# A change to a kernel

A Trainium2 kernel in Tile for eight cores. Each change is traced through the code before it is run; then its result is given, and at the end why.

## The inputs

From the reference program:

~~~python
kernel_name = 'mk_seq_preln_d1_jaxref_r8_57d99f'
~~~

The reference program's inputs, by name, type and shape, before any split over the cores:

~~~text
L0_attn_x: bfloat16 [16, 512, 128]
L0_attn_wq_w: bfloat16 [128, 128]
L0_attn_wq_b: bfloat16 [128]
L0_attn_wk_w: bfloat16 [128, 128]
L0_attn_wk_b: bfloat16 [128]
L0_attn_wv_w: bfloat16 [128, 128]
L0_attn_wv_b: bfloat16 [128]
L0_attn_wo_w: bfloat16 [128, 128]
L0_attn_wo_b: bfloat16 [128]
L0_ffn_w_gate: bfloat16 [352, 128]
L0_ffn_w_up: bfloat16 [352, 128]
L0_ffn_w_down: bfloat16 [128, 352]
~~~

## The kernel

This version passes the check below.

~~~python
import concourse.tile as tile
import concourse.bass as bass
from concourse import mybir
F32, F16, BF16 = mybir.dt.float32, mybir.dt.float16, mybir.dt.bfloat16
A = mybir.AluOpType
AF = mybir.ActivationFunctionType
AX = mybir.AxisListType
CORES = ("core_a", "core_b", "hbm")
ONE_DOWN = 1.0 - 2.0**-12
ONES16 = 0.007826805114746094
def input_shard_spec():
    return {
        "L0_attn_x": (CORES, None, None),
        "L0_ffn_w_gate": (CORES, None),
        "L0_ffn_w_up": (CORES, None),
        "L0_ffn_w_down": (("core_a", "core_b"), "hbm"),
    }
PLAN = """
st03/V st00/V st01/V wqt/T st02/V st13/V ag0/V lcc/P wqe/S wvt/T st11/V lcw/P wkt/T bkf/P rl0/S xt0/T st12/V lch/P
wke/S xn03/P xn01/V wve/S xn00/V xe0/S xn02/V st10/V lcv/P xnT0/T ag1/V xnTe0/V rl1/S bqs/V xn13/P xn12/V pq0/T xn11/V
xn10/V pk0/T qe00/V v0/T ke00/S xnT1/T w1a/V ve0/S w1b/V L00/T w1c/V xnTe1/S w1d/V L01/T bvf/P m00/V ent/P qe01/S pq1/T
bob/P m01/V ke01/S L02/T wo/T qe10/S L03/T m02/V pk1/T woe/S m03/V qe11/S L11/T ke11/S m11/V R0/T L10/T r0/S woc/T
L12/T m10/V woh/S ke10/S X00/T m12/V L13/T X01/T e00/S v1/T m13/V L22/T e01/S X03/T m22/V R1/T e03/S X02/T L20/T r1/V
e02/S L23/T wol/V X11/T m20/V Ew/S X10/T e11/S O0/T m23/V e10/S L21/T i0/V X13/T m21/V X12/T e13/S L32/T n0/V e12/S
R2/T m32/V L31/T r2/S O1/T m31/V ve1/S X21/T i1/V L33/T n1/V e21/S X22/T m33/V oT0/T e22/S L30/T oTe0/V X23/T X20/T
m30/V e23/S px0/T e20/S R3/T px1/T sq0/S r3/V va0/V X32/T sq1/S xc0/V rs0/P X33/T qw/V e32/S O2/T e33/S X30/T sd0/V
am0/V mw/P va1/V e30/S X31/T i2/V xc1/V rs1/P wt/T sx0/V e31/S iv0/V am1/V we/S xv0/P O3/T sd1/V n2/S sx1/V ws/P iv1/V
xt1/T E0/S i3/V xv1/P n3/V cl0/V E1/S xe1/V oT1/T t0/P tbl/S oTe1/V q0/P cl1/V px2/T t1/V xq0/P q1/V xq1/V wc/P xT0/T
sq2/S Ap1/T xTe0/V xT1/T Ag0/T Au0/T xc2/S Ag1/T va2/V xTe1/V rs2/P As0/S am2/V Ap0/T Ax0/S Au1/T Bg1/T As1/S sd2/V
Ah0/P Bu1/T sx2/V Bs1/S iv2/V Bg0/T Ah1/V Bs0/S xv2/P Aam/V Bx1/S Bu0/T Bh1/P E2/S Ash/V Aiv/V Bx0/S cl2/V Axv/P t2/V
q2/V xq2/V Bh0/P AE/S xT2/T Acl/V Bam/V At/P xTe2/S Cg1/T Bsh/V Cu1/T Biv/V Cs1/S Cg0/T Bxv/P Cu0/T Aq/V Cs0/S Dg0/T
Ch1/V Ds0/S Eg0/T Ch0/V Du0/T Am1/P BE/S Cam/V Eu0/T Am0/P Dx0/S AT1/T Bcl/V Dp0/T Es0/S Csh/V Dh0/P Ep0/T Civ/V Ahe1/S
Bt/V AT0/T Cxv/P Ad1/T Ahe0/S Bq/V Ay1/S Ex0/S Ad0/T Bm1/V Bp1/T G01/P CE/S Bm0/P Dam/V BT1/T Ay0/V Dsh/V Eh0/P Bhe1/V
Bp0/T Div/V BT0/T Ct/V Bd1/T G00/P Dxv/P Bhe0/S Ccl/V By1/S Bd0/T Eam/V G11/P Cp0/T Cq/V By0/S DE/S G10/P Cp1/T Esh/V
Cm0/P Eiv/V Dcl/V Exv/V Cm1/P Dt/V CT0/T EE/S Che0/V Dq/V CT1/T Et/V Dm0/P Cd0/T Che1/S Ecl/V Eq/V Cy0/S DT0/T G20/P
Em0/V Cd1/T Dhe0/V Cy1/V ET0/T G21/P Dd0/T Ehe0/S Dy0/S Ed0/T G30/P Ey0/S G31/P"""
def kernel(tc, ins, outs):
    nc = tc.nc
    x_in = ins["L0_attn_x"]
    out = outs[0]
    V, S, G, T = nc.vector, nc.scalar, nc.gpsimd, nc.tensor
    from contextlib import ExitStack
    ctx = ExitStack()
    with ctx:
        cst = ctx.enter_context(tc.sbuf_pool(name="cst", bufs=1))
        wk = ctx.enter_context(tc.sbuf_pool(name="wk", bufs=3))
        wk8 = ctx.enter_context(tc.sbuf_pool(name="wk8", bufs=8))
        ps = ctx.enter_context(tc.psum_pool(name="ps", bufs=2))
        ps1 = ctx.enter_context(tc.psum_pool(name="ps1", bufs=1))
        def pt(tag, shape, dt, name):
            return (ps1 if tag in ("m", "t") else ps).tile(shape, dt, name=name, tag=tag)
        x_sb = cst.tile([128, 2, 4, 128], BF16, name="x_sb")
        w_sb = {n: cst.tile([128, 128], BF16, name=n + "_sb") for n in ("wq", "wk", "wv", "wo")}
        bq = cst.tile([128, 1], BF16, name="bq")
        bk = cst.tile([128, 1], BF16, name="bk")
        bo = cst.tile([128, 1], BF16, name="bo")
        bv = cst.tile([128, 1], BF16, name="bv")
        zz = cst.tile([128, 512], F16, name="zz")
        V.memset(zz[:].bitcast(F32), 0.0)
        wf = cst.tile([128, 176], BF16, name="wf")
        V.memset(wf[:], 0.0)
        def load_x(b, eng):
            eng.dma_start(out=x_sb[:, b], in_=x_in[b].rearrange("(p t) f -> p t f", t=4))
        def load_b(t, n, eng):
            with nc.allow_non_contiguous_dma(reason="small bias"):
                eng.dma_start(out=t[:], in_=ins[f"L0_attn_{n}_b"][:].rearrange("(d o) -> d o", o=1))
        load_x(0, nc.sync)
        load_x(1, nc.scalar)
        nc.sync.dma_start(out=w_sb["wq"][:], in_=ins["L0_attn_wq_w"][:, :])
        nc.scalar.dma_start(out=w_sb["wk"][:], in_=ins["L0_attn_wk_w"][:, :])
        load_b(bk, "wk", nc.scalar)
        load_b(bq, "wq", nc.sync)
        nc.sync.dma_start(out=w_sb["wv"][:], in_=ins["L0_attn_wv_w"][:, :])
        nc.sync.dma_start(out=wf[0:44, 0:128], in_=ins["L0_ffn_w_gate"][:, :])
        nc.sync.dma_start(out=wf[44:88, 0:128], in_=ins["L0_ffn_w_up"][:, :])
        nc.sync.dma_start(out=wf[96:128, :], in_=ins["L0_ffn_w_down"][:, :])
        nc.sync.dma_start(out=w_sb["wo"][:], in_=ins["L0_attn_wo_w"][:, :])
        load_b(bv, "wv", nc.sync)
        load_b(bo, "wo", nc.sync)
        idb = cst.tile([128, 128], BF16, name="idb")
        idh = cst.tile([128, 128], F16, name="idh")
        cen = cst.tile([128, 128], BF16, name="cen")
        mhalf = cst.tile([128, 8], F32, name="mhalf")
        qT = cst.tile([128, 2, 2, 512], F16, name="qT")
        kT = cst.tile([128, 2, 2, 512], F16, name="kT")
        va = cst.tile([128, 2, 4, 2, 65], F16, name="va")
        mcz = cst.tile([128, 4, 4, 128], F16, name="mcz")
        hq = cst.tile([128, 8, 384], BF16, name="hq")
        wfq = cst.tile([128, 192], F16, name="wfq")
        bqs = cst.tile([128, 1], F32, name="bqs")
        bkf = cst.tile([128, 1], F32, name="bkf")
        bvf = cst.tile([128, 1], F32, name="bvf")
        bob = cst.tile([128, 128], BF16, name="bob")
        xn = cst.tile([128, 2, 4, 128], F16, name="xn")
        st = cst.tile([128, 8, 6], F32, name="st")
        mv = cst.tile([128, 8, 2], F32, name="mv")
        rs1 = cst.tile([128, 8], F32, name="rs1")
        wT = {}
        state = {}
        qw = {}
        def warm(n, tag="m"):
            p = pt(tag, [128, 512], F32, "pwarm")
            for _ in range(n):
                T.matmul(p[:], lhsT=zz[:, 0:128], rhs=zz[:], start=True, stop=True)
        xT = cst.tile([128, 2, 512], BF16, name="xT")
        xnT = cst.tile([128, 2, 512], F16, name="xnT")
        def q_evac(b, h, on_dve=False):
            hs = slice(h * 64, h * 64 + 64)
            if on_dve:
                V.tensor_scalar(out=qT[0:64, b, h, :], in0=state["q", b][hs, :], scalar1=0.125, scalar2=bqs[hs, :], op0=A.mult, op1=A.add)
            else:
                S.activation(out=qT[0:64, b, h, :], in_=state["q", b][hs, :], func=AF.Identity, scale=0.125, bias=bqs[hs, :])
        def k_evac(b, h, on_dve=False):
            hs = slice(h * 64, h * 64 + 64)
            if on_dve:
                V.tensor_scalar(out=kT[0:64, b, h, :], in0=state["k", b][hs, :], scalar1=bkf[hs, :], scalar2=None, op0=A.add)
            else:
                S.activation(out=kT[0:64, b, h, :], in_=state["k", b][hs, :], func=AF.Identity, bias=bkf[hs, :])
        ops = []
        fns = {}
        def op(name, eng, dur, deps, fn, alloc=None, uses=(), lag=0.0, rel=0.0):
            ops.append((name, eng, dur, deps, alloc, uses, lag, rel))
            fns[name] = fn
        ENG = {"V": V, "P": G, "S": S}
        def ecopy(e, out, in_):
            if e == "S":
                S.copy(out=out, in_=in_)
            else:
                ENG[e].tensor_copy(out=out, in_=in_)
        def ebias(e, out, in_, bias):
            if e == "S":
                S.activation(out=out, in_=in_, func=AF.Identity, bias=bias)
            else:
                V.tensor_scalar(out=out, in0=in_, scalar1=bias, scalar2=None, op0=A.add)
        state2 = {}
        K = state2
        op("lcv", "P", 0.07, [], lambda e: G.memset(va[:, :, :, :, 64:65], 1.0))
        op("lcw", "P", 0.04, [], lambda e: G.memset(wfq[:, 176:192], 0.0))
        def f(e):
            G.memset(cen[:], -1.0 / 128)
            G.affine_select(out=cen[:], in_=cen[:], compare_op=A.not_equal, fill=127.0 / 128, base=0, pattern=[[-1, 128]], channel_multiplier=1)
        op("lcc", "P", 0.5, [], f)
        op("lch", "P", 0.24, [], lambda e: G.memset(hq[:].rearrange("p i (c j) -> p i c j", c=2)[:, :, :, 176:192], 0.0))
        for n in ("wq", "wk", "wv"):
            def f(e, n=n):
                K[n] = p = pt("t" if n == "wv" else "o", [128, 128], BF16, "p_wt")
                T.transpose(p[:], w_sb[n][:], idb[:])
            op(n + "t", "T", 0.11, [], f, alloc="t" if n == "wv" else "o", rel={"wq": 11.75, "wk": 12.1, "wv": 12.6}[n])
            wT[n] = cst.tile([128, 128], BF16, name=n + "T")
            op(n + "e", ("S", "V"), (0.16, 0.13), [n + "t"], lambda e, n=n: ecopy(e, wT[n][:], K[n][:]), uses=[n + "t"])
        op("bqs", "V", 0.07, [], lambda e: V.tensor_scalar(out=bqs[:], in0=bq[:], scalar1=0.125, scalar2=None, op0=A.mult), rel=13.0)
        op("bkf", ("V", "P"), (0.07, 0.1), [], lambda e: ecopy(e, bkf[:], bk[:]), rel=12.6)
        for b in range(2):
            rel = (11.15, 11.65)[b]
            for t in range(4):
                op(f"st{b}{t}", "V", 0.20, [], lambda e, i=b * 4 + t, b=b, t=t: V.bn_stats(out=st[:, i, :], in_=x_sb[:, b, t, :]), rel=rel)
            def f(e, b=b):
                for i in range(b * 4, b * 4 + 4):
                    V.bn_aggr(out=mv[:, i, :], in_=st[:, i, :])
                V.tensor_scalar(out=rs1[:, b * 4:b * 4 + 4], in0=mv[:, b * 4:b * 4 + 4, 1], scalar1=1e-5, scalar2=None, op0=A.add)
            op(f"ag{b}", "V", 0.43, [f"st{b}{t}" for t in range(4)], f)
            def f(e, b=b):
                r = rs1[:, b * 4:b * 4 + 4]
                if e == "S":
                    S.activation(out=r, in_=r, func=AF.Ln)
                    S.activation(out=r, in_=r, func=AF.Exp, scale=-0.5)
                else:
                    G.tensor_tensor(out=r, in0=r, in1=mhalf[:, 0:4], op=A.pow)
            op(f"rl{b}", ("S", "P"), (0.4, 0.98), [f"ag{b}"], f)
            for t in range(4):
                def f(e, b=b, t=t):
                    i = b * 4 + t
                    ENG[e].tensor_scalar(out=xn[:, b, t, :], in0=x_sb[:, b, t, :], scalar1=mv[:, i, 0:1], scalar2=rs1[:, i:i + 1],
                                         op0=A.subtract, op1=A.mult)
                op(f"xn{b}{t}", ("V", "P"), (0.22, 0.76), [f"rl{b}"], f)
            def f(e, b=b):
                K["xnT", b] = p = pt("m", [128, 4, 128], F16, "p_xnT")
                for t in range(4):
                    T.transpose(p[:, t, :], xn[:, b, t, :], idh[:])
            op(f"xnT{b}", "T", (0.43, 0.26)[b], [f"xn{b}{t}" for t in range(4)], f, alloc="m")
            op(f"xnTe{b}", ("V", "S"), (0.33, 0.48), [f"xnT{b}"], lambda e, b=b: ecopy(e, xnT[:, b, :], K["xnT", b][:].rearrange("p t f -> p (t f)")), uses=[f"xnT{b}"])
            tag = "Xo"[b]
            for n in ("q", "k"):
                def f(e, b=b, n=n, tag=tag):
                    state[n, b] = p = pt(tag, [128, 512], F32, "p_" + n)
                    T.matmul(p[:], lhsT=wT["w" + n][:], rhs=xnT[:, b, :], start=True, stop=True)
                op(f"p{n}{b}", "T", (0.43, 0.26)[b], [f"xnTe{b}", f"w{n}e"], f, alloc=tag)
            for h in range(2):
                op(f"qe{b}{h}", ("S", "V"), (0.57, 0.66), [f"pq{b}", "bqs"], lambda e, b=b, h=h: q_evac(b, h, e == "V"), uses=[f"pq{b}"])
                op(f"ke{b}{h}", ("S", "V"), (0.57, 0.66), [f"pk{b}", "bkf"], lambda e, b=b, h=h: k_evac(b, h, e == "V"), uses=[f"pk{b}"])
            def f(e, b=b):
                K["xT", b] = p = pt("X", [128, 4, 128], BF16, "p_xT")
                for t in range(4):
                    T.transpose(p[:, t, :], x_sb[:, b, t, :], idb[:])
            op(f"xt{b}", "T", (0.43, 0.26)[b], [], f, alloc="X", rel=rel + 0.2)
            op(f"xe{b}", ("V", "S"), (0.33, 0.48), [f"xt{b}"], lambda e, b=b: ecopy(e, xT[:, b, :], K["xT", b][:].rearrange("p t f -> p (t f)")), uses=[f"xt{b}"])
        for b in range(2):
            def f(e, b=b):
                K["v", b] = pv = pt("t", [128, 4, 2, 64], F32, "p_v")
                for t in range(4):
                    T.matmul(pv[:, t].rearrange("p h d -> p (h d)"), lhsT=xnT[:, b, t * 128:(t + 1) * 128], rhs=wT["wv"][:], start=True, stop=True)
            op(f"v{b}", "T", 0.27, [f"xnTe{b}", "wve"], f, alloc="t")
            op(f"ve{b}", ("S", "V"), (0.48, 0.60), [f"v{b}"], lambda e, b=b: ecopy(e, va[:, b, :, :, 0:64], K["v", b][:]), uses=[f"v{b}"])
        op("bvf", ("V", "P"), (0.07, 0.1), [], lambda e: ecopy(e, bvf[:], bv[:]), rel=17.5)
        op("bob", ("V", "P"), (0.14, 0.25), [], lambda e: ecopy(e, bob[:], bo[:].broadcast_to([128, 128])), rel=18.0)
        pieces = [("A", 0, (0, 1)), ("B", 0, (2, 3)), ("C", 1, (0, 1)), ("DE", 1, (2, 3))]
        ya = [cst.tile([128, 8, 128 * len(ts)], BF16, name=f"ya{i}") for i, (_, b, ts) in enumerate(pieces)]
        cc_box = []
        stack = ExitStack()
        wr = cst.tile([128, 8, 184], F16, name="wr")
        wsend = cst.tile([128, 184], F16, name="wsend")
        wdC = cst.tile([128, 4, 32], F16, name="wdC")
        wv3 = wf[:].rearrange("p (b k) -> p b k", k=16)
        def f(e):
            qw["am"] = am = wk.tile([128, 11, 1], F32, name="amw")
            V.tensor_reduce(out=am[:, :, 0], in_=wv3, axis=AX.X, op=A.max, apply_absolute_value=True)
        op("w1a", "V", 0.25, [], f, rel=16.0)
        def f(e):
            qw["s"] = s_ = wk.tile([128, 11, 1], F32, name="sw")
            V.tensor_scalar(out=s_[:], in0=qw["am"][:], scalar1=1.0 / 6, scalar2=1e-12, op0=A.mult, op1=A.max)
        op("w1b", "V", 0.07, ["w1a"], f)
        def f(e):
            qw["iv"] = iv = wk.tile([128, 11, 1], F32, name="ivw")
            V.reciprocal(out=iv[:], in_=qw["s"][:])
        op("w1c", "V", 0.14, ["w1b"], f)
        def f(e):
            qw["xv"] = xv = wk.tile([128, 176], F32, name="xvw")
            V.scalar_tensor_tensor(out=xv[:].rearrange("p (b k) -> p b k", k=16), in0=wv3, scalar=ONE_DOWN,
                                   in1=qw["iv"][:].broadcast_to([128, 11, 16]), op0=A.mult, op1=A.mult)
        op("w1d", "V", 0.25, ["w1c"], f)
        def f(e):
            K["Ew"] = E = wk.tile([128, 176], BF16, name="Ew")
            S.activation(out=E[:], in_=qw["xv"][:], func=AF.Abs, scale=512.0)
        op("Ew", "S", 0.24, ["w1d"], f)
        def f(e):
            E, q = K["Ew"], wk.tile([128, 176], BF16, name="qw")
            V.tensor_scalar(out=E[:], in0=E[:], scalar1=640.0, scalar2=None, op0=A.max)
            t = wk.tile([128, 176], F16, name="tw")
            V.tensor_tensor(out=t[:], in0=qw["xv"][:], in1=E[:], op=A.add)
            V.tensor_tensor(out=q[:], in0=t[:], in1=E[:], op=A.subtract)
            K["qw"] = q
        op("qw", "V", 0.75, ["Ew"], f)
        op("mw", ("P", "V"), (0.43, 0.25), ["qw", "lcw"], lambda e: ENG[e].tensor_tensor(
            out=wfq[:, 0:176].rearrange("p (b k) -> p b k", k=16), in0=K["qw"][:].rearrange("p (b k) -> p b k", k=16),
            in1=qw["s"][:].broadcast_to([128, 11, 16]), op=A.mult))
        def f(e):
            K["w"] = p = pt("t", [128, 3, 128], F16, "p_w")
            T.transpose(p[:, 0, :], wfq[:, 0:128], idh[:])
            T.transpose(p[0:64, 1, :], wfq[:, 128:192], idh[:])
            T.transpose(p[64:128, 1, :], wfq[:, 0:64], idh[:])
            T.transpose(p[:, 2, :], wfq[:, 64:192], idh[:])
        op("wt", "T", 0.41, ["mw"], f, alloc="t")
        def f(e):
            p = K["w"]
            ecopy(e, wsend[:, 0:88], p[:, 0, 0:88])
            ecopy(e, wsend[:, 88:184].rearrange("p (a n) -> p a n", a=3), p[:, :, 96:128])
        op("we", ("V", "S"), (0.23, 0.30), ["wt"], f, uses=["wt"])
        def f(e):
            cc_box.append(stack.enter_context(tc.collective(replica_groups=[list(range(8))], shared_outs=[t[:] for t in ya] + [wr[:]], sems=2 * len(pieces) + 1)))
        op("ent", "P", 0.3, [], f, rel=12.5)
        def f(e):
            cc = cc_box[0]
            cc.remote_dma_broadcast_einops(wr[:], wsend[:], remote_sem=cc.sems[-1], repeat="R p f -> S p R f")
            cc.wait_inc(cc.sems[-1], 16, acquire=[wr[:]])
        op("ws", "P", 0.1, ["we", "ent"], f, lag=1.8)
        def f(e):
            G.tensor_copy(out=wdC[0:64], in_=wr[0:64, 0::2, 120:152])
            G.tensor_copy(out=wdC[64:128], in_=wr[64:128, 1::2, 120:152])
        op("wc", "P", 0.46, ["ws"], f)
        def f(e):
            K["wo"] = p = pt("t", [128, 128], BF16, "p_wt")
            T.transpose(p[:], w_sb["wo"][:], idb[:])
        op("wo", "T", 0.1, [], f, alloc="t", rel=17.5)
        woT = cst.tile([128, 128], BF16, name="woT")
        wT["wo"] = woT
        op("woe", "S", 0.16, ["wo"], lambda e: S.copy(out=woT[:], in_=K["wo"][:]), uses=["wo"])
        woh = cst.tile([128, 128], F16, name="woh")
        wol = cst.tile([128, 128], F16, name="wol")
        def f(e):
            K["woc"] = p = pt("o", [128, 128], F32, "p_woc")
            T.matmul(p[:], lhsT=w_sb["wo"][:], rhs=cen[:], start=True, stop=True)
        op("woc", "T", 0.1, ["lcc"], f, alloc="o", rel=17.5)
        op("woh", "S", 0.16, ["woc"], lambda e: S.copy(out=woh[:], in_=K["woc"][:]), uses=["woc"])
        op("wol", "V", 0.2, ["woh"], lambda e: V.tensor_tensor(out=wol[:], in0=K["woc"][:], in1=woh[:], op=A.subtract), uses=["woc"])
        on = cst.tile([128, 2, 4, 128], F16, name="on")
        for u in range(4):
            b, h = divmod(u, 2)
            src = [f"qe{b}{h}", f"ke{b}{h}"]
            for t in range(4):
                def f(e, u=u, b=b, h=h, t=t):
                    K["L", u, t] = pl = pt("L", [128, 512], F32, "pl")
                    T.matmul(pl[:], lhsT=qT[:, b, h, t * 128:(t + 1) * 128], rhs=kT[:, b, h, :], start=True, stop=True)
                op(f"L{u}{t}", "T", 0.26, src, f, alloc="L")
                op(f"m{u}{t}", "V", 0.60, [f"L{u}{t}"], lambda e, u=u, t=t: V.tensor_reduce(
                    out=mcz[:, u, t, 64:65], in_=K["L", u, t][:], axis=AX.X, op=A.max, negate=True), uses=[f"L{u}{t}"])
            def f(e, u=u):
                K["R", u] = pr = pt("m", [128, 512], F16, "p_mr")
                for t in range(4):
                    T.transpose(pr[:, t * 128:(t + 1) * 128], mcz[:, u, t, :], idh[:])
            op(f"R{u}", "T", 0.26, [f"m{u}{t}" for t in range(4)], f, alloc="m")
            op(f"r{u}", ("V", "S"), (0.33, 0.48), [f"R{u}"], lambda e, u=u, b=b, h=h: ecopy(e, qT[64:65, b, h, :], K["R", u][64:65, :]), uses=[f"R{u}"])
            ex = cst.tile([128, 4, 512], F16, name=f"ex{u}")
            for t in range(4):
                def f(e, u=u, b=b, h=h, t=t):
                    K["X", u, t] = pe = pt("X", [128, 512], F32, "pe")
                    T.matmul(pe[:], lhsT=kT[:, b, h, t * 128:(t + 1) * 128], rhs=qT[:, b, h, :], start=True, stop=True)
                op(f"X{u}{t}", "T", 0.26, [f"r{u}"], f, alloc="X")
                op(f"e{u}{t}", "S", 0.48, [f"X{u}{t}"], lambda e, u=u, t=t, ex=ex: S.activation(
                    out=ex[:, t, :], in_=K["X", u, t][:], func=AF.Exp), uses=[f"X{u}{t}"])
            def f(e, u=u, b=b, h=h, ex=ex):
                K["O", u] = po = pt("o", [128, 4, 65], F32, "p_o")
                for t in range(4):
                    for j in range(4):
                        T.matmul(po[:, t, :], lhsT=ex[:, j, t * 128:(t + 1) * 128], rhs=va[:, b, j, h, :], start=(j == 0), stop=(j == 3))
            op(f"O{u}", "T", 0.53, [f"e{u}{t}" for t in range(4)] + [f"ve{b}", "lcv"], f, alloc="o")
            def f(e, u=u):
                K["ri", u] = ri = wk.tile([128, 4, 1], F32, name="ri")
                V.reciprocal(out=ri[:], in_=K["O", u][:, :, 64:65])
            op(f"i{u}", "V", 0.09, [f"O{u}"], f, uses=[f"O{u}"])
            def f(e, u=u, b=b, h=h):
                if e == "S":
                    for t in range(4):
                        S.activation(out=on[:, b, t, h * 64:h * 64 + 64], in_=K["O", u][:, t, 0:64], func=AF.Copy, scale=K["ri", u][:, t, :])
                else:
                    V.tensor_tensor(out=on[:, b, :, h * 64:h * 64 + 64], in0=K["O", u][:, :, 0:64], in1=K["ri", u][:].broadcast_to([128, 4, 64]), op=A.mult)
            op(f"n{u}", ("V", "S"), (0.34, 0.52), [f"i{u}"], f, uses=[f"O{u}"])
        onT = cst.tile([128, 2, 512], F16, name="onT")
        xqT = cst.tile([128, 2, 512], F16, name="xqT")
        y = cst.tile([128, 2, 4, 128], BF16, name="y")
        for b in range(2):
            def f(e, b=b):
                K["oT", b] = p = pt("t", [128, 4, 128], F16, "p_onT")
                for t in range(4):
                    T.transpose(p[:, t, :], on[:, b, t, :], idh[:])
            op(f"oT{b}", "T", 0.27, [f"n{2 * b}", f"n{2 * b + 1}"], f, alloc="t")
            op(f"oTe{b}", ("S", "V"), (0.57, 0.39), [f"oT{b}", "bvf"], lambda e, b=b: ebias(
                e, onT[:, b, :], K["oT", b][:].rearrange("p t f -> p (t f)"), bvf[:]), uses=[f"oT{b}"])
        XP = [(0, (0, 1)), (0, (2, 3)), (1, (0, 1, 2, 3))]
        piece = {}
        for i, (b, ts) in enumerate(XP):
            n = len(ts)
            W = 128 * n
            for t in ts:
                piece[b, t] = i
            def tl(w, dt, nm, i=i, n=n):
                return wk.tile([128, w], dt, name=f"{nm}_{n}")
            def f(e, i=i, b=b, ts=ts, n=n):
                K["px", i] = px = pt("o", [128, n, 128], F32, "p_x1")
                for j, t in enumerate(ts):
                    ts_ = slice(t * 128, (t + 1) * 128)
                    T.matmul(px[:, j, :], lhsT=xT[:, b, ts_], rhs=cen[:], start=True, stop=False)
                    T.matmul(px[:, j, :], lhsT=bob[:], rhs=cen[:], start=False, stop=False)
                    T.matmul(px[:, j, :], lhsT=onT[:, b, ts_], rhs=wol[:], start=False, stop=False)
                    T.matmul(px[:, j, :], lhsT=onT[:, b, ts_], rhs=woh[:], start=False, stop=True)
            op(f"px{i}", "T", 0.27 * n, [f"oTe{b}", f"xe{b}", "woh", "wol", "bob", "lcc"], f, alloc="o")
            def f(e, i=i, W=W, tl=tl):
                K["xc", i] = xc = tl(W, F32, "xc")
                ecopy(e, xc[:], K["px", i][:].rearrange("p t f -> p (t f)"))
            op(f"xc{i}", ("S", "V"), (0.07 + 0.105 * n, 0.065 + 0.133 * n), [f"px{i}"], f, uses=[f"px{i}"])
            def f(e, i=i, W=W, n=n, tl=tl):
                K["ss", i] = ss = tl(n, F32, "ss")
                junk = tl(W, F16, "junk")
                for j in range(n):
                    S.activation(out=junk[:, j * 128:(j + 1) * 128], in_=K["px", i][:, j, :], func=AF.Square, accum_out=ss[:, j:j + 1])
            op(f"sq{i}", "S", 0.25 * n, [f"px{i}"], f, uses=[f"px{i}"])
            def f(e, i=i, n=n, tl=tl):
                K["va", i] = va2 = tl(n, F32, "va2")
                V.tensor_scalar(out=va2[:], in0=K["ss", i][:], scalar1=1.0 / 128, scalar2=1e-5, op0=A.mult, op1=A.add)
            op(f"va{i}", "V", 0.07, [f"sq{i}"], f)
            def f(e, i=i, n=n, tl=tl):
                va2 = K["va", i]
                K["rs", i] = rs2 = tl(n, F32, "rs2")
                if e == "S":
                    S.activation(out=rs2[:], in_=va2[:], func=AF.Ln)
                    S.activation(out=rs2[:], in_=rs2[:], func=AF.Exp, scale=-0.5)
                else:
                    G.tensor_tensor(out=rs2[:], in0=va2[:], in1=mhalf[:, 0:n], op=A.pow)
            if b == 0:
                op(f"rs{i}", ("S", "P"), (0.4, 0.98), [f"va{i}"], f)
            else:
                op(f"rs{i}", "P", 0.98, [f"va{i}"], f)
            def f(e, i=i, n=n, tl=tl):
                K["am", i] = am = tl(8 * n, F32, "amx")
                V.tensor_reduce(out=am[:], in_=K["xc", i][:].rearrange("p (b k) -> p b k", k=16), axis=AX.X, op=A.max, apply_absolute_value=True)
            op(f"am{i}", "V", 0.065 + 0.134 * n, [f"xc{i}"], f)
            def f(e, i=i, n=n, tl=tl):
                K["sd", i] = sd = tl(n, F32, "sd")
                V.scalar_tensor_tensor(out=sd[:], in0=K["va", i][:], scalar=1e-12, in1=K["rs", i][:], op0=A.mult, op1=A.mult)
            op(f"sd{i}", "V", 0.07, [f"rs{i}"], f)
            def f(e, i=i, n=n, tl=tl):
                K["s", i] = s_ = tl(8 * n, F32, "sx")
                V.scalar_tensor_tensor(out=s_[:].rearrange("p (t b) -> p t b", b=8), in0=K["am", i][:].rearrange("p (t b) -> p t b", b=8), scalar=1.0 / 6,
                                       in1=K["sd", i][:].rearrange("p (t o) -> p t o", o=1).broadcast_to([128, n, 8]), op0=A.mult, op1=A.max)
            op(f"sx{i}", "V", 0.1, [f"sd{i}", f"am{i}"], f)
            def f(e, i=i, n=n, tl=tl):
                K["iv", i] = iv = tl(8 * n, F32, "ivx")
                V.reciprocal(out=iv[:], in_=K["s", i][:])
            op(f"iv{i}", "V", 0.07 + 0.05 * n, [f"sx{i}"], f)
            def f(e, i=i, n=n, W=W, tl=tl):
                K["xv", i] = xv = tl(W, F32, "xvx")
                ENG[e].tensor_tensor(out=xv[:].rearrange("p (b k) -> p b k", k=16), in0=K["xc", i][:].rearrange("p (b k) -> p b k", k=16),
                                     in1=K["iv", i][:].rearrange("p (b o) -> p b o", o=1).broadcast_to([128, 8 * n, 16]), op=A.mult)
            op(f"xv{i}", ("V", "P"), (0.065 + 0.134 * n, 0.04 + 0.24 * n), [f"iv{i}"], f)
            def f(e, i=i, W=W, tl=tl):
                K["E", i] = E = tl(W, BF16, "Ex")
                S.activation(out=E[:], in_=K["xv", i][:], func=AF.Abs, scale=512.0)
            op(f"E{i}", "S", 0.09 + 0.107 * n, [f"xv{i}"], f)
            op(f"cl{i}", "V", 0.065 + 0.034 * n, [f"E{i}"], lambda e, i=i: V.tensor_scalar(out=K["E", i][:], in0=K["E", i][:], scalar1=640.0, scalar2=None, op0=A.max))
            def f(e, i=i, W=W, tl=tl):
                K["t", i] = t_ = tl(W, F16, "tx")
                if e == "V":
                    V.scalar_tensor_tensor(out=t_[:], in0=K["E", i][:], scalar=640.0, in1=K["xv", i][:], op0=A.max, op1=A.add)
                else:
                    G.tensor_tensor(out=t_[:], in0=K["xv", i][:], in1=K["E", i][:], op=A.add)
            op(f"t{i}", *((("V", "P"), (0.065 + 0.134 * n, 0.1 + 0.25 * n), [f"cl{i}"]) if b == 0 else ("V", 0.065 + 0.134 * n, [f"E{i}"])), f)
            def f(e, i=i, W=W, tl=tl):
                K["q", i] = q_ = tl(W, BF16, "qx")
                ENG[e].tensor_tensor(out=q_[:], in0=K["t", i][:], in1=K["E", i][:], op=A.subtract)
            op(f"q{i}", ("V", "P"), (0.065 + 0.067 * n, 0.1 + 0.25 * n), [f"t{i}", f"cl{i}"], f)
            def f(e, i=i, n=n, W=W, tl=tl):
                K["xq", i] = xq = tl(W, F16, "xq")
                ENG[e].tensor_tensor(out=xq[:].rearrange("p (b k) -> p b k", k=16), in0=K["q", i][:].rearrange("p (b k) -> p b k", k=16),
                                     in1=K["s", i][:].rearrange("p (b o) -> p b o", o=1).broadcast_to([128, 8 * n, 16]), op=A.mult)
            op(f"xq{i}", ("V", "P"), (0.065 + 0.134 * n, 0.06 + 0.235 * n), [f"q{i}"], f)
            def f(e, i=i, n=n):
                K["xqT", i] = p = pt("t", [128, n, 128], F16, "p_xqT")
                for j in range(n):
                    T.transpose(p[:, j, :], K["xq", i][:, j * 128:(j + 1) * 128], idh[:])
            op(f"xT{i}", "T", 0.108 * n, [f"xq{i}"], f, alloc="t")
            op(f"xTe{i}", ("V", "S"), (0.065 + 0.067 * n, 0.07 + 0.105 * n), [f"xT{i}"], lambda e, i=i, b=b, ts=ts: ecopy(
                e, xqT[:, b, ts[0] * 128:(ts[-1] + 1) * 128], K["xqT", i][:].rearrange("p t f -> p (t f)")), uses=[f"xT{i}"])
        def rs(b, t):
            i = piece[b, t]
            j = XP[i][1].index(t)
            return K["rs", i][:, j:j + 1]
        rs2d = cst.tile([128, 1], F32, name="rs2d")
        op("tbl", "S", 1.38, [f"e{u}{t}" for u in range(4) for t in range(4)] + [f"rs{i}" for i, (b, ts) in enumerate(XP) if b == 0],
           lambda e: S.activation(out=rs2d[:], in_=mhalf[:, 0:1], func=AF.Silu))
        def unit(name, b, ts):
            n = len(ts)
            N, B = 352 * n, 22 * n
            ptag = {"D": "L", "E": "X"}.get(name, "o")
            D = {}
            def tl(w, dt, nm):
                return wk.tile([128, w], dt, name=f"{nm}{n}")
            D["hh"] = None
            for u, t in enumerate(ts):
                def f(e, t=t):
                    D["pg", t] = pg = pt("L", [128, 352], F32, "pg")
                    T.matmul(pg[:], lhsT=xqT[:, b, t * 128:(t + 1) * 128], rhs=wr[:, :, 0:44], start=True, stop=True)
                op(f"{name}g{u}", "T", 0.29, [f"xTe{piece[b, t]}", "ws"], f, alloc="L")
                def f(e, t=t):
                    D["sg", t] = sg = wk8.tile([128, 352], F32, name="sg")
                    S.activation(out=sg[:], in_=D["pg", t][:], func=AF.Silu, scale=rs(b, t))
                op(f"{name}s{u}", "S", 0.44, [f"{name}g{u}", "tbl"], f, uses=[f"{name}g{u}"])
                def f(e, t=t):
                    D["pu", t] = pu = pt("X", [128, 352], F32, "pu")
                    T.matmul(pu[:], lhsT=xqT[:, b, t * 128:(t + 1) * 128], rhs=wr[:, :, 44:88], start=True, stop=True)
                op(f"{name}u{u}", "T", 0.29, [f"{name}g{u}"], f, alloc="X")
                def f(e, t=t):
                    D["us", t] = us = wk8.tile([128, 352], F32, name="us")
                    S.activation(out=us[:], in_=D["pu", t][:], func=AF.Copy, scale=rs(b, t))
                op(f"{name}x{u}", ("N", "S"), (0, 0.44), [f"{name}u{u}"], f, uses=[f"{name}u{u}"])
                def f(e, u=u, t=t):
                    if D["hh"] is None:
                        D["hh"] = tl(N, F32, "hh")
                    if e == "P":
                        G.tensor_tensor(out=D["hh"][:, u * 352:(u + 1) * 352], in0=D["us", t][:], in1=D["sg", t][:], op=A.mult)
                        return
                    V.scalar_tensor_tensor(out=D["hh"][:, u * 352:(u + 1) * 352], in0=D["pu", t][:], scalar=rs(b, t), in1=D["sg", t][:],
                                           op0=A.mult, op1=A.mult)
                op(f"{name}h{u}", ("V", "P"), (0.5, 0.88), [f"{name}s{u}", f"{name}x{u}"], f, uses=[f"{name}u{u}"])
            def f(e):
                D["am"] = am = tl(B, F32, "amh")
                V.tensor_reduce(out=am[:], in_=D["hh"][:].rearrange("p (b k) -> p b k", k=16), axis=AX.X, op=A.max, apply_absolute_value=True)
            op(f"{name}am", "V", 0.07 + 0.365 * n, [f"{name}h{u}" for u in range(n)], f)
            def f(e):
                D["s"] = s = tl(B, F32, "sh")
                V.tensor_scalar(out=s[:], in0=D["am"][:], scalar1=1.0 / 6, scalar2=1e-12, op0=A.mult, op1=A.max)
            op(f"{name}sh", "V", 0.09, [f"{name}am"], f)
            def f(e):
                D["iv"] = iv = tl(B, F32, "ivh")
                V.reciprocal(out=iv[:], in_=D["s"][:])
            op(f"{name}iv", "V", 0.07 + 0.135 * n, [f"{name}sh"], f)
            def f(e):
                D["xv"] = xv = tl(N, F32, "xvh")
                ENG[e].tensor_tensor(out=xv[:].rearrange("p (b k) -> p b k", k=16), in0=D["hh"][:].rearrange("p (b k) -> p b k", k=16),
                                     in1=D["iv"][:].rearrange("p (b o) -> p b o", o=1).broadcast_to([128, B, 16]), op=A.mult)
            op(f"{name}xv", ("V", "P"), (0.06 + 0.37 * n, 0.13 + 0.595 * n), [f"{name}iv"], f)
            def f(e):
                D["E"] = E = tl(N, BF16, "Eh")
                S.activation(out=E[:], in_=D["xv"][:], func=AF.Abs, scale=512.0)
            op(f"{name}E", "S", 0.1 + 0.29 * n, [f"{name}xv"], f)
            op(f"{name}cl", "V", 0.065 + 0.092 * n, [f"{name}E"], lambda e: V.tensor_scalar(out=D["E"][:], in0=D["E"][:], scalar1=640.0, scalar2=None, op0=A.max))
            def f(e):
                D["t"] = tt = tl(N, F16, "th")
                if e == "V":
                    V.scalar_tensor_tensor(out=tt[:], in0=D["E"][:], scalar=640.0, in1=D["xv"][:], op0=A.max, op1=A.add)
                else:
                    G.tensor_tensor(out=tt[:], in0=D["xv"][:], in1=D["E"][:], op=A.add)
            op(f"{name}t", *((("V", "P"), (0.07 + 0.365 * n, 0.13 + 0.67 * n), [f"{name}cl"]) if name in "AB" else ("V", 0.07 + 0.365 * n, [f"{name}E"])), f)
            def f(e):
                D["q"] = q = tl(N, BF16, "qh")
                ENG[e].tensor_tensor(out=q[:], in0=D["t"][:], in1=D["E"][:], op=A.subtract)
            op(f"{name}q", ("V", "P"), (0.07 + 0.18 * n, 0.13 + 0.67 * n), [f"{name}t", f"{name}cl"], f)
            for u, t in enumerate(ts):
                def f(e, u=u, t=t):
                    ENG[e].tensor_tensor(out=hq[:, b * 4 + t].rearrange("p (c j) -> p c j", c=2)[:, :, 0:176].rearrange("p c (b k) -> p c b k", k=16),
                                         in0=D["q"][:, u * 352:(u + 1) * 352].rearrange("p (c b k) -> p c b k", c=2, k=16),
                                         in1=D["s"][:, u * 22:(u + 1) * 22].rearrange("p (c b o) -> p c b o", c=2, o=1).broadcast_to([128, 2, 11, 16]), op=A.mult)
                op(f"{name}m{u}", ("V", "P"), (0.43, 0.73), [f"{name}q", "lch"], f)
                def f(e, u=u, t=t):
                    D["py", u] = py = pt(ptag, [128, 128], F32, "p_y")
                    T.matmul(py[:], lhsT=idb[:], rhs=x_sb[:, b, t, :], start=True, stop=False)
                    T.matmul(py[:], lhsT=bob[:], rhs=idb[:], start=False, stop=False)
                    T.matmul(py[:], lhsT=onT[:, b, t * 128:(t + 1) * 128], rhs=woT[:], start=False, stop=False)
                op(f"{name}p{u}", "T", 0.32, [f"woe", f"oTe{b}", "bob"], f, alloc=ptag)
                def f(e, u=u, t=t):
                    D["ph", u] = ph = pt("m", [128, 3, 128], BF16, "p_hT")
                    for c in range(3):
                        T.transpose(ph[:, c, :], hq[:, b * 4 + t, c * 128:(c + 1) * 128], idb[:])
                op(f"{name}T{u}", "T", 0.32, [f"{name}m{u}"], f, alloc="m")
                def f(e, u=u, t=t):
                    D["hT", u] = hT = wk8.tile([128, 3, 128], BF16, name="hT")
                    if e == "V":
                        V.tensor_copy(out=hT[:], in_=D["ph", u][:])
                    else:
                        S.copy(out=hT[:], in_=D["ph", u][:])
                op(f"{name}he{u}", ("S", "V"), (0.37, 0.27), [f"{name}T{u}"], f, uses=[f"{name}T{u}"])
                def f(e, u=u, t=t):
                    py, hT = D["py", u], D["hT", u]
                    T.matmul(py[:], lhsT=hT[:, 0, :], rhs=wr[:, 0::2, 88:120], start=False, stop=False)
                    T.matmul(py[:], lhsT=hT[:, 1, :], rhs=wdC[:].rearrange("p a n -> p (a n)"), start=False, stop=False)
                    T.matmul(py[:], lhsT=hT[:, 2, :], rhs=wr[:, 1::2, 152:184], start=False, stop=True)
                op(f"{name}d{u}", "T", 0.32, [f"{name}he{u}", f"{name}p{u}", "wc"], f)
                op(f"{name}y{u}", ("S", "V"), (0.16, 0.20), [f"{name}d{u}"], lambda e, u=u, t=t: ecopy(e, y[:, b, t, :], D["py", u][:]), uses=[f"{name}p{u}"])
        def gather(i, u):
            _, b, ts = pieces[i]
            cc_box[0].remote_dma_broadcast_einops(ya[i][:, :, u * 128:(u + 1) * 128], y[:, b, ts[u], :],
                                                  remote_sem=cc_box[0].sems[2 * i + u], repeat="R p f -> S p R f")
        for n, b, ts in (("A", 0, (0, 1)), ("B", 0, (2, 3)), ("C", 1, (0, 1)), ("D", 1, (2,)), ("E", 1, (3,))):
            unit(n, b, ts)
        for i, (n, _, _) in enumerate(pieces):
            for u in range(2):
                op(f"G{i}{u}", "P", 0.1, [f"{n[u]}y0" if len(n) > 1 else f"{n}y{u}"], lambda e, i=i, u=u: gather(i, u))
        E_ = mybir.EngineType
        with tc.manual_schedule(engines={E_.DVE, E_.Activation, E_.Pool, E_.PE}):
            V.memset(mhalf[:], -0.5)
            V.memset(qT[64:128].rearrange("p a b f -> p (a b f)").bitcast(F32), 0.0)
            G.memset(idb[:], 0.0)
            G.affine_select(out=idb[:], in_=idb[:], compare_op=A.not_equal, fill=1.0, base=0, pattern=[[-1, 128]], channel_multiplier=1)
            V.tensor_copy(out=idh[:], in_=idb[:])
            S.preload_act_table_set("natural_log_exp_and_others")
            G.memset(kT[64:128].rearrange("p a b f -> p (a b f)").bitcast(F32), 0.0)
            G.memset(kT[64:65].rearrange("p a b f -> p (a b f)").bitcast(F32), ONES16)
            G.memset(mcz[:].rearrange("p a b f -> p (a b f)").bitcast(F32), 0.0)
            warm(5)
            with stack:
                for tok in PLAN.split():
                    name, e = tok.split("/")
                    fns[name](e)
                for i in range(len(pieces)):
                    for u in range(2):
                        cc_box[0].wait_inc(cc_box[0].sems[2 * i + u], 16, acquire=[ya[i][:, :, u * 128:(u + 1) * 128]])
        ov = out[:, :, :].rearrange("(r b) (p t) f -> b p r t f", b=2, t=4)
        for i, (_, b, ts) in enumerate(pieces):
            nc.sync.dma_start(out=ov[b][:, :, ts[0]:ts[-1] + 1, :].rearrange("p r t f -> p r (t f)"), in_=ya[i][:])
~~~

## The check

Each version is built for the chip and then run in the instruction-level simulator with its race detector on. The run must end, and the outputs must be finite and agree with the reference within bounds. A version can fail by a data race, a semaphore race, a deadlock, NaN or inf, wrong values, a read of memory that it has not written, or a refusal by the build. The simulator fills memory that was never written with NaN and refuses most reads of bytes that still belong to an earlier tile. Tile gives a tile its slot at its first write; tiles of one tag take their slots in the order in which the code first writes them, while other ready work may be reordered; a deadlock over slots is found when the kernel is built.

## Change 1, to the kernel above

~~~diff
--- before.py
+++ after.py
@@ -16,24 +16,25 @@
         "L0_ffn_w_down": (("core_a", "core_b"), "hbm"),
     }
 PLAN = """
-st03/V st00/V st01/V wqt/T st02/V st13/V ag0/V lcc/P wqe/S wvt/T st11/V lcw/P wkt/T bkf/P rl0/S xt0/T st12/V lch/P
-wke/S xn03/P xn01/V wve/S xn00/V xe0/S xn02/V st10/V lcv/P xnT0/T ag1/V xnTe0/V rl1/S bqs/V xn13/P xn12/V pq0/T xn11/V
-xn10/V pk0/T qe00/V v0/T ke00/S xnT1/T w1a/V ve0/S w1b/V L00/T w1c/V xnTe1/S w1d/V L01/T bvf/P m00/V ent/P qe01/S pq1/T
-bob/P m01/V ke01/S L02/T wo/T qe10/S L03/T m02/V pk1/T woe/S m03/V qe11/S L11/T ke11/S m11/V R0/T L10/T r0/S woc/T
-L12/T m10/V woh/S ke10/S X00/T m12/V L13/T X01/T e00/S v1/T m13/V L22/T e01/S X03/T m22/V R1/T e03/S X02/T L20/T r1/V
-e02/S L23/T wol/V X11/T m20/V Ew/S X10/T e11/S O0/T m23/V e10/S L21/T i0/V X13/T m21/V X12/T e13/S L32/T n0/V e12/S
-R2/T m32/V L31/T r2/S O1/T m31/V ve1/S X21/T i1/V L33/T n1/V e21/S X22/T m33/V oT0/T e22/S L30/T oTe0/V X23/T X20/T
-m30/V e23/S px0/T e20/S R3/T px1/T sq0/S r3/V va0/V X32/T sq1/S xc0/V rs0/P X33/T qw/V e32/S O2/T e33/S X30/T sd0/V
-am0/V mw/P va1/V e30/S X31/T i2/V xc1/V rs1/P wt/T sx0/V e31/S iv0/V am1/V we/S xv0/P O3/T sd1/V n2/S sx1/V ws/P iv1/V
-xt1/T E0/S i3/V xv1/P n3/V cl0/V E1/S xe1/V oT1/T t0/P tbl/S oTe1/V q0/P cl1/V px2/T t1/V xq0/P q1/V xq1/V wc/P xT0/T
-sq2/S Ap1/T xTe0/V xT1/T Ag0/T Au0/T xc2/S Ag1/T va2/V xTe1/V rs2/P As0/S am2/V Ap0/T Ax0/S Au1/T Bg1/T As1/S sd2/V
-Ah0/P Bu1/T sx2/V Bs1/S iv2/V Bg0/T Ah1/V Bs0/S xv2/P Aam/V Bx1/S Bu0/T Bh1/P E2/S Ash/V Aiv/V Bx0/S cl2/V Axv/P t2/V
-q2/V xq2/V Bh0/P AE/S xT2/T Acl/V Bam/V At/P xTe2/S Cg1/T Bsh/V Cu1/T Biv/V Cs1/S Cg0/T Bxv/P Cu0/T Aq/V Cs0/S Dg0/T
-Ch1/V Ds0/S Eg0/T Ch0/V Du0/T Am1/P BE/S Cam/V Eu0/T Am0/P Dx0/S AT1/T Bcl/V Dp0/T Es0/S Csh/V Dh0/P Ep0/T Civ/V Ahe1/S
-Bt/V AT0/T Cxv/P Ad1/T Ahe0/S Bq/V Ay1/S Ex0/S Ad0/T Bm1/V Bp1/T G01/P CE/S Bm0/P Dam/V BT1/T Ay0/V Dsh/V Eh0/P Bhe1/V
-Bp0/T Div/V BT0/T Ct/V Bd1/T G00/P Dxv/P Bhe0/S Ccl/V By1/S Bd0/T Eam/V G11/P Cp0/T Cq/V By0/S DE/S G10/P Cp1/T Esh/V
-Cm0/P Eiv/V Dcl/V Exv/V Cm1/P Dt/V CT0/T EE/S Che0/V Dq/V CT1/T Et/V Dm0/P Cd0/T Che1/S Ecl/V Eq/V Cy0/S DT0/T G20/P
-Em0/V Cd1/T Dhe0/V Cy1/V ET0/T G21/P Dd0/T Ehe0/S Dy0/S Ed0/T G30/P Ey0/S G31/P"""
+st02/V st01/V xt0/T st00/V st03/V st10/V wkt/T ag0/V lcv/P wqt/T lcw/P wvt/T bkf/V st12/V rl0/S st13/V wke/S xn02/P
+xn03/V xe0/S xn00/V xn01/V wve/S st11/V lch/P wqe/V xnT0/T ent/P ag1/V lcc/P xnTe0/V rl1/S bqs/V xn11/P xn13/V pk0/T
+xn12/V xn10/V pq0/T ke00/V xnT1/T qe00/S v0/T w1a/V xnTe1/S w1b/V L01/T ve0/S L00/T bvf/P m01/V qe01/S pq1/T bob/P
+m00/V ke01/S L02/T w1c/V qe10/S L03/T m02/V pk1/T qe11/S m03/V L10/T ke11/S w1d/V woc/T R0/T m10/V L12/T Ew/S r0/S
+L11/T m12/V woh/S ke10/S X01/T v1/T m11/V L13/T e01/S X00/T m13/V L20/T e00/S X02/T m20/V ve1/S L22/T R1/T e02/S X03/T
+m22/V L23/T r1/S m23/V L21/T e03/S wo/T X10/T m21/V L33/T e10/S X11/T m33/V L32/T e11/S R2/T m32/V X13/T r2/S L30/T
+X12/T e13/S m30/V O0/T e12/S L31/T wol/V i0/V X21/T woe/S m31/V n0/S O1/T e21/S X22/T i1/V R3/T n1/V e22/S X23/T r3/V
+oT0/T e23/S X30/T oTe0/V X33/T e30/S qw/V px0/T e33/S X31/T sq0/S mw/P X32/T px1/T e31/S va0/V xc0/V rs0/P wt/T e32/S
+am0/V X20/T sq1/S we/V xt1/T sd0/V O3/T ws/P e20/S sx0/V xc1/V iv0/V va1/V O2/T i3/V xv0/P am1/V rs1/S n3/S sd1/V i2/V
+sx1/V E0/S n2/V tbl/S wc/P iv1/V xe1/V oT1/T cl0/V oTe1/V t0/P xv1/V px2/T q0/V E1/S px3/T xq0/P sq2/S cl1/V t1/V xc2/S
+xT0/T va2/V q1/V sq3/S rs2/P xTe0/V xq1/V xc3/S Ag0/T va3/V Ag1/T am2/V xT1/T As0/S Au0/T rs3/P sd2/V Au1/T xTe1/V
+As1/S Ap1/T sx2/V Bg1/T iv2/V Ax0/S am3/V Bg0/T xv2/P sd3/V sx3/V Bu1/T Ah1/V Ap0/T Ah0/P E2/S iv3/V Bx1/S Bu0/T cl2/V
+t2/V Bs1/S xv3/P Aam/V Bh1/P E3/S Bs0/S q2/V Ash/V cl3/V Aiv/V xq2/P Bh0/V Axv/P xT2/T t3/V xTe2/S Bam/V Cg0/T Cu0/T
+q3/V AE/S Bsh/V Cg1/T xq3/P Biv/V Cx0/S Acl/V Bxv/P xT3/T Cs0/S At/V Cu1/T xTe3/S Cs1/S Eg0/T Aq/V Ch0/P BE/S Dg0/T
+Ch1/V Du0/T Ds0/S Am1/P Bcl/V Cam/V Es0/S Bt/P AT1/T Am0/V Dp0/T Ahe1/S Eu0/T Csh/V Civ/V AT0/T Dh0/V Cxv/P Ad1/T
+Ahe0/S Bq/V Ay1/S Ex0/S Ad0/T Bm0/V Ay0/S Bm1/P Dam/V CE/S G00/P BT0/T Bp0/T Bp1/T Bhe0/V Eh0/P G01/P Dsh/V Ccl/V Bd0/T
+BT1/T Div/V Ep0/T By0/S Ct/V Bhe1/S G10/P Dxv/P Bd1/T Cp0/T Cq/V By1/S DE/S G11/P Eam/V Cp1/T Cm0/P Dt/V Esh/V Cm1/P
+CT0/T Eiv/V Dcl/V Exv/V Che0/S Dq/V EE/S CT1/T Dm0/P Cd0/T Et/V Che1/S Cy0/S Ecl/V DT0/T G20/P Eq/V Cd1/T Em0/V Dhe0/S
+Cy1/S ET0/T G21/P Dd0/T Ehe0/V Dy0/S Ed0/T G30/P Ey0/V G31/P"""
 def kernel(tc, ins, outs):
     nc = tc.nc
     x_in = ins["L0_attn_x"]
@@ -335,7 +336,7 @@
             op(f"oT{b}", "T", 0.27, [f"n{2 * b}", f"n{2 * b + 1}"], f, alloc="t")
             op(f"oTe{b}", ("S", "V"), (0.57, 0.39), [f"oT{b}", "bvf"], lambda e, b=b: ebias(
                 e, onT[:, b, :], K["oT", b][:].rearrange("p t f -> p (t f)"), bvf[:]), uses=[f"oT{b}"])
-        XP = [(0, (0, 1)), (0, (2, 3)), (1, (0, 1, 2, 3))]
+        XP = [(0, (0, 1)), (0, (2, 3)), (1, (0, 1)), (1, (2, 3))]
         piece = {}
         for i, (b, ts) in enumerate(XP):
             n = len(ts)
~~~

### Trace

1. The diff, hunk by hunk.
   - Hunk 1 replaces the whole `PLAN` string. It changes the per-engine order on DVE, Activation, Pool and PE, and the order of first writes under PSUM tags `o`, `X`, `L`, `m`, `t` and the `wk` tags. It adds the tokens `px3 sq3 xc3 va3 rs3 am3 sd3 sx3 iv3 xv3 E3 cl3 t3 q3 xq3 xT3 xTe3` and `Cx0`, and some ops change engine (for example `bkf/V`, `wqe/V`, `r3/V`).
   - Hunk 2 changes `XP` from three pieces to four. Piece 2 was `(1, (0, 1, 2, 3))`; now piece 2 is `(1, (0, 1))` and piece 3 is `(1, (2, 3))`. This touches every tile made by `tl(w, dt, nm)` with `name=f"{nm}_{n}"`, the `px`/`xqT` PSUM tiles, and the index `rs(b, t)`.

2. Shapes after hunk 2. All four pieces have n = 2, W = 256. `p_x1` is [128, 2, 128] F32, 1 KiB, inside a bank; `p_xqT` is 512 bytes. `xTe{i}` writes `xqT[:, b, ts[0]*128:(ts[-1]+1)*128]`: piece 2 fills columns 0 to 255 and piece 3 fills 256 to 511 of b = 1. Units C, D and E depend on `xTe{piece[b, t]}`: C on xTe2, D and E on xTe3. The plan has `xTe2/S` before `Cg0/T` and `xTe3/S` before `Eg0/T`, `Dg0/T`. Data coverage closes.

3. Which engine forms run? `rs2/S` and `rs3` matter for the activation table. The tokens are `rs2/V`? The plan reads `sq3/S rs2/P` and later `rs3/P`, so both take the `G.tensor_tensor(... op=A.pow)` branch on SBUF operands `va2` and `mhalf`. No Ln or Exp runs after `tbl/S`, so the Silu set is not displaced by them. `xc2/S` and `xc3/S` read PSUM on ScalarE, which may read it. `xq2/P` and `xq3/P` read only SBUF. Legal.

4. PSUM tag `o`, two slots, in the new order of first writes: wkt, wqt, pq1, pk1, woc, O0, O1, px0, px1, O3, O2, px2, px3, Ap1, Ap0, Bp0, Bp1, Cp0, Cp1.
   - woc needs pq1 free: `qe10/S` and `qe11/S` come before `woc/T`.
   - O0 needs pk1 free: `ke10/S` comes before `O0/T`. O1 needs woc free: `wol/V` comes before `O1/T`.
   - px2 needs O3's slot: `i3/V`, `n3/S` precede it. px3 needs O2's: `n2/S` precedes it.
   - Ap1 needs px2 free: `sq2/S`, `xc2/S`. Ap0 needs px3 free: `sq3/S`, `xc3/S`. All stand earlier.
   - Bp0 and Bp1 need `Ay1/S` and `Ay0/S`, both earlier.
   Tag `o` closes.

5. The `wk` tags, `bufs=3`. Before the change each `_2` tag had two tiles (i = 0, 1) and each `_4` tag had one. Now each `_2` tag has four tiles for three slots, so the tile of piece 3 needs one of the three slots back; in this order piece 0's tile is the first due for release, so the first write waits for every accessor of piece 0's tile. Does every such accessor run without waiting on piece 3? Tag by tag:
   - `xc_2`: tile 0 is last read by `xv0/P`, well before `xc3/S`. Closes.
   - `ss_2`, `junk_2`: tile 0 is done by `va0/V`, `sq0/S`. Closes.
   - `va2_2`: tile 0 is read by `rs0/P` and `sd0/V`, both before `va3/V`. Closes.
   - `amx_2`, `sd_2`: read by `sx0/S`? The token sequence is `am0/V ... e20/S sx0/V`, so `sx0` is on DVE, before `am3/V`. Closes.
   - `sx_2`: tile 0 is last read by `xq0/P`, before `sx3/V`. `ivx_2`: `xv0/P`. `xvx_2`: tile 0 is read by `E0/S` and `t0/P`, before `xv3/P`. `Ex_2`: `q0/V` precedes `E3/S`. `tx_2`: `q0/V`. `qx_2`: `xq0/P`. `xq_2`: `xT0/T` precedes `xq3/P`. All close.
   - `rs2_2`: this tile lives longer, since the units read it through `return K["rs", i][:, j:j + 1]`. It needs its own step.

6. Readers of `K["rs", 0]`, which covers b = 0, t = 0 and 1, unit A:
   - `sd0/V`, early.
   - `As0/S` and `As1/S`: `func=AF.Silu, scale=rs(b, t)`.
   - `Ax0/S`: `func=AF.Copy, scale=rs(b, t)`.
   - `Ah1/V`: the V branch, `V.scalar_tensor_tensor(... in0=D["pu", t][:], scalar=rs(b, t), ...)` with t = 1, so column 1 of piece 0.
   - `Ah0/P` takes the P branch, reading `us` and `sg`, not rs.

7. Where does `rs3/P` stand? The plan segment is `As0/S Au0/T rs3/P sd2/V Au1/T xTe1/V As1/S Ap1/T sx2/V Bg1/T iv2/V Ax0/S am3/V Bg0/T xv2/P sd3/V sx3/V Bu1/T Ah1/V`. The first write of the fourth `rs2_2` tile is thus listed before `As1`, `Ax0` and `Ah1`, three accessors of the first tile.
   - Slots: rs0 takes slot 0, rs1 slot 1, rs2 slot 2. rs3 needs one back. Piece 1's tile is read by unit B (`Bs0`, `Bs1`, `Bx0`/`Bx1`), later still, and piece 2's tile by unit C. No slot comes back sooner than slot 0.
   - On ScalarE, `As1/S` and `Ax0/S` can run without rs3: after `xc3/S` and `As0/S` the queue holds only these, fed by `Ag1` and `Au0`. That part alone would only be a stall on Pool.

8. Does `Ah1/V` depend on rs3? DVE order in this segment: `sd2, xTe1, sx2, iv2, am3, sd3, sx3, Ah1`. The op `sd3` is `V.scalar_tensor_tensor(out=sd[:], in0=K["va", i][:], scalar=1e-12, in1=K["rs", i][:], ...)` with i = 3, so it reads the tile that `rs3` writes. It stands ahead of `Ah1` on the same engine, and the kernel runs under `tc.manual_schedule(engines={E_.DVE, E_.Activation, E_.Pool, E_.PE})`, which pins the listed order. The Trainium skill's TensorE page states that the VectorE queue is strict FIFO, so `Ah1` cannot overtake `sd3`.
   The ring: `rs3` (Pool) waits for the release of piece 0's rs tile; that release waits for `Ah1` (DVE); `Ah1` is behind `sd3`; `sd3` waits for `rs3`. It is closed on every schedule, with no dependence on timing.

9. Could the slot be freed earlier because `Ah1` is traced after rs3's first write? A release depends on all accessors of a tile, and `Ah1` names the old tile object `K["rs", 0]`. An earlier release would instead make `Ah1` read another tile's bytes. The rule for slots points to the waiting form, and such a cycle is found when the kernel is built.

10. Did the older version hold this ring? There the `rs2_2` tag had two tiles and `rs2_4` one, all within three slots, so no rs write waited. The unit tags with n = 2 (`hh2`, `xvh2`, and so on) carry A, B and C, three tiles in three slots, and are unchanged; `wk8` `sg` has eight tiles in eight slots.

11. Remaining places. `wsend`, `wr` and the collective keep their ops, with `ent/P` before `ws/P` and `wc/P` after it. `bkf/V` precedes `ke00/V`; `lcv/P` precedes `O0/T`; `lcc/P` precedes `woc/T`. The gathers keep the order G00 to G31, each after its `y`. SBUF does not grow: `_2` tiles were already sized for three slots and the `_4` tags vanish.

12. Weighing: one fault is certain, the four-tiles-in-three-slots ring on `rs2_2` through `rs3/P`, `sd3/V` and `Ah1/V`. Nothing else met earlier was found. The forecast is a deadlock over slots, found when the kernel is built.

Verdict before the run: it deadlocks (chance of passing: 4 in 100).

### Result

The version deadlocked.

~~~text
concourse.bass_interp.DeadlockException: Deadlock detected!
Tile rs2_2_684 (needed by I-685, InstTensorTensor from kernel.py::378) is waiting for a slot of tag 'rs2_2' (without tag= or offset=, a tile's tag is its name) of pool 'wk' (bufs=3); all of that tag's slots are held by rs2_2_509, rs2_2_585, rs2_2_662.
Tile pu_730 (needed by I-731, InstMatmult from kernel.py::459) is waiting for a slot of tag 'X' of pool 'ps' (bufs=2); all of that tag's slots are held by pu_688, pu_715.
If the tiles on a line above must be live at the same time, raise bufs= for their tag or give some of them another tag.
Core 0, ins I-710, InstTensorTensor from kernel.py::402 deadlocked waiting for instruction I-685, InstTensorTensor from kernel.py::378 to start in instruction I-710
Core 0, ins I-712, InstTensorScalarPtr from kernel.py::389 deadlocked waiting for instruction I-685, InstTensorTensor from kernel.py::378 to complete in instruction I-712
Core 0, ins I-714, InstTensorScalarPtr from kernel.py::393 deadlocked waiting for instruction I-712, InstTensorScalarPtr from kernel.py::389 to complete in instruction I-714
Core 0, ins I-718, InstTensorScalarPtr from kernel.py::471 deadlocked waiting for instruction I-714, InstTensorScalarPtr from kernel.py::393 to start in instruction I-718
Core 0, ins I-723, InstTensorTensor from kernel.py::469 deadlocked waiting for instruction I-710, InstTensorTensor from kernel.py::402 to start in instruction I-723
Core 0, ins I-725, InstActivation from kernel.py::407 deadlocked waiting for instruction I-710, InstTensorTensor from kernel.py::402 to complete in instruction I-725
Core 0, ins I-727, InstReciprocal from kernel.py::398 deadlocked waiting for instruction I-714, InstTensorScalarPtr from kernel.py::393 to complete in instruction I-727
Core 0, ins I-727, InstReciprocal from kernel.py::398 deadlocked waiting for instruction I-718, InstTensorScalarPtr from kernel.py::471 to start in instruction I-727
[cut]
~~~

## Trying a fix

Steps 7 and 8 found this fault: `rs2_2_684` with I-685 is `rs3/P`, I-712 is `sd3`, I-714 `sx3` and I-718 `Ah1`. The `pu_730` wait (`Bu0`) follows from it. Four `rs2_2` tiles must live together, so only that tag needs more slots; pool `wk8` has eight.

~~~diff
--- before.py
+++ after.py
@@ -371,5 +371,5 @@
             def f(e, i=i, n=n, tl=tl):
                 va2 = K["va", i]
-                K["rs", i] = rs2 = tl(n, F32, "rs2")
+                K["rs", i] = rs2 = wk8.tile([128, n], F32, name=f"rs2_{n}")
                 if e == "S":
                     S.activation(out=rs2[:], in_=va2[:], func=AF.Ln)
~~~

Each of the four rs tiles now gets its own slot, so `rs3/P` waits for no reader of piece 0 and the four-piece `XP` and the new `PLAN` stay. The new tag costs eight slots of 8 bytes before padding. Recounting the tags `X`, `L`, `o`, `m` and `t` in the new order shows every release listed before the write that needs it. What remains is a fault hidden behind the deadlock, such as a race, which no count here suggests. Chance of passing: 88 in 100.

The patched version passed the check.

The run confirms the cause: with `rs2` alone moved to `wk8`, the deadlock is gone and no second fault shows. The patched version was not run on a chip. The patch cures the fault for the check and gives up only space, since the tag has eight slots for four tiles; the new `PLAN` and the four-piece `XP` stay whole. Another place to mend is `PLAN`, with `rs3/P`, `sd3/V` and `sx3/V` moved behind `Ah1/V`; that order was not run.

## Why change 1 failed

The rule comes from the slot message and the code: when all slots of its tag are held, a tile's first write waits until every accessor of one of the tiles that hold them is done, and a fixed engine order can put the last of those accessors behind a reader of the new tile. Before the change the three pieces made two `rs2_2` tiles and one `rs2_4`, both within the `bufs=3` of `wk`, so no rs write waited for a slot.

On a chip. The build stops while the instructions are being ordered, so no program exists and nothing reaches a chip.

The trace in hindsight. The forecast was right, by the right cause. Steps 6 to 8 decided it, and they hold. The patched version bears out step 5 as well: the other `_2` tags stayed in `wk` with four tiles for three slots, and the check passed.

Step 1 is false where it lists "`r3/V`" as an engine change: the old plan also has `r3/V`.

Step 4 is false in "`n2/S` precedes it": the new plan has `n2/V`. That token does stand before `px3/T`, so tag `o` still closes.

Steps 3 and 5 first name tokens that stand nowhere in the new plan (`rs2/S` and `rs2/V`, `sx0/S`), but each then gives the right one (`rs2/P`, `sx0/V`), and their conclusions hold.

Step 7 is false where it lists `Bx0` among the readers of piece 1's tile: the new plan has no `Bx0`, and `Bh0/V` reads that tile instead. `Bh0/V` stands behind `Ah1/V`, so the tile is still released later than piece 0's.

Step 9 settled the release by the slot rule; the result confirms the waiting form.

Step 11 is false where the gathers "keep the order G00 to G31": the old plan has G01 before G00 and G11 before G10, and the new plan swaps both pairs. Each gather does stand after its `y`, so the slip changes nothing.

To carry over. When a split gives a tag more tiles than its pool has slots, check for each tile beyond the slots that at least one of the earlier tiles that hold them has no accessor that waits, directly or through other instructions (by the fixed engine order, by data, by a slot of another tag or otherwise), for the first write of the new one.
